# Thresholded attention, layer norms and a top-two mixture of eight experts

A Trainium2 kernel in raw Bass, and a series of changes to it. Each change is traced through the code, then its result is given.

For each of four batches the kernel forms a 512 by 512 similarity matrix, finds a threshold per row, and keeps the sigmoids of the entries that reach it as `A`. PE adds `A` and its transpose in PSUM banks 0 to 3, the vector engine adds the result times `c2` to a scaled `x` in `xb`, and SP stores that as the first part of the output. The scalar engine then writes normalised rows into `rows[b]`, PE computes gate scores, the vector engine's `choose` picks two experts per token, and the pool engine scatters the rows to `routed` by indirect DMA. Afterwards a loop over experts loads 128-row blocks into `xtile`, runs the two-layer network with weights split into high and low parts, and accumulates into the output by DMA. All order between engines comes from hand-placed semaphore counts, and many buffers share bytes between phases.

## The inputs

The reference program's inputs, by name, type and shape:

~~~text
x: float32 [4, 512, 512]
ctx_512: float32 [4, 512, 128]
g_xattn: float32 [1]
g_ffn: float32 [1]
L0_xattn_Wq: float32 [128, 128]
L0_xattn_Wk: float32 [128, 128]
L0_xattn_gamma_raw: float32 []
L0_ffn_gate_w: float32 [8, 512]
L0_ffn_w1: float32 [8, 1024, 512]
L0_ffn_w2: float32 [8, 512, 1024]
L0_ffn_w3: float32 [8, 1024, 512]
~~~

## The kernel

This version passes the check below. Parts that the changes do not touch are left out, as marked.

~~~python
from contextlib import ExitStack
import concourse.bass as bass
from concourse import mybir
F32 = mybir.dt.float32
F32R = mybir.dt.float32r
BF16 = mybir.dt.bfloat16
I8 = mybir.dt.int8
I32 = mybir.dt.int32
U32 = mybir.dt.uint32
ALU = mybir.AluOpType
ACT = mybir.ActivationFunctionType
AX = mybir.AxisListType
P = 128
B, N, D = 4, 512, 512
TOKENS = B * N
TB = N // P
TILES = B * TB
HALF = TILES // 2
KTH = int(N * 0.3)
SIM_SCALE = 1.0 / (32.0 ** 0.5 * 4.0)
EPS = 1e-5
XBUFS = 3
EARLY = 2
E, I = 8, 1024
DC = D // P
IC = I // P
COLS = 512
REGION = TOKENS + P
META = D
ROW = D + E + 1
GROUPS, OPS, OPW = 3, 4, 1024
SEARCH = 4
ON_VECTOR = 2
WINDOW = 8
AIM = KTH - (WINDOW + 1) / 2
ON_POOL = 12
BIG = 3.0e38
W2_BY_ACT = 3
MOST_BLOCKS = 2 * TOKENS // P + E
def build(nc, x, ctxT, wqT, wkT, gateT, weights, gains, out):
    routed = nc.dram_tensor("routed", (E * REGION, ROW), F32).ap()
    x_tiles = x.rearrange("(b i p) d -> b p i d", p=P, i=TB)
    out_tiles = out[0:TOKENS, :].rearrange("(b i p) d -> b p i d", p=P, i=TB)
    w_groups = weights.rearrange("e p (q n) -> e q p n", q=GROUPS)
    stack = ExitStack()
    with stack:
        def sb(name, shape, dt=F32, on=stack):
            return on.enter_context(nc.sbuf_tensor(name, shape, dt))
        def sem(name):
            return stack.enter_context(nc.semaphore(name))
# ... lines 51 to 66 left out
        S = sb("S", [P, TILES, N], F32, part1)
# ... lines 68 to 146 left out
        QT, KT = ([work[:, first + 512 * k:first + 512 * (k + 1)] for k in range(2)] for first in (3072, 4096))
        flags = [work[:, 3072 + 256 * k:3328 + 256 * k].bitcast(BF16) for k in range(ON_VECTOR)]
        signs = [work[:, 3840 + 128 * k:3968 + 128 * k].bitcast(I8) for k in range(2 * (HALF - ON_VECTOR))]
        IN_WORK = (4096 + TB * ROW + 2 * D) // N
        masked = [work[:, N * k:N * (k + 1)] for k in range(IN_WORK)]
        masked += [rows_own[:, :, :].rearrange("p i n -> p (i n)")[:, N * k:N * (k + 1)] for k in range(TILES - IN_WORK)]
        below = [raw[:, 2, TB * D + 128 * k:TB * D + 128 * (k + 1)].bitcast(I8) for k in range(TILES)]
        left_over = masked[TILES - 1]
        A = [work[:, 2048 * k:2048 * (k + 1)].rearrange("p (i n) -> p i n", i=TB) for k in range(2)]
        rows = [rows_own, work[:, 4096:4096 + TB * ROW].rearrange("p (i n) -> p i n", i=TB),
                S[:, :, :].rearrange("p t n -> p (t n)")[:, 0:TB * ROW].rearrange("p (i n) -> p i n", i=TB), rows_own]
        xfT = [work[:, 4096 + TB * ROW + D * k:4096 + TB * ROW + D * (k + 1)] for k in range(2)]
        xb = [xb_own[:, k, :, :] for k in range(XBUFS - 1)] + [raw[:, 2, 0:TB * D].rearrange("p (i n) -> p i n", i=TB)]
        bank = [stack.enter_context(nc.psum_tensor(f"bank{k}", [P, COLS], F32)) for k in range(8)]
        GATE, UP, Y_BANK, X_BANK = (0, 2), (1, 3), 7, 6
        H_BANK = (4, 5)
        scores_ps = bank[6][:, 0:TB * E].rearrange("p (i e) -> p i e", e=E)
# ... lines 164 to 199 left out
        def entry(eng, row, e, least, most):
            return eng.value_load(table[0:1, bass.ds(e + row * E, 1)], min_val=least, max_val=most)
        def blocks(eng, e):
            first = entry(eng, 0, e, 0, MOST_BLOCKS - 1)
            end = entry(eng, 1, e, 1, MOST_BLOCKS)
            return eng.Fori(first, end)
        block = stack.enter_context(nc.Block())
        @block.sync
        def _(sp):
# ... lines 209 to 212 left out
            for b in range(XBUFS):
                sp.dma_start(xb[b][:, :, :], x_tiles[b]).then_inc(x_in[b], 16)
            sp.dma_start(gate_w[:, :, :], gateT).then_inc(gate_in, 16)
            for q in range(2):
                sp.dma_start(raw[:, q, :], w_groups[0, q]).then_inc(raw_in_0[q], 16)
            for b in range(B):
                k = b % XBUFS
                sp.wait_ge(x1_set, TB * (b + 1))
                sp.dma_start(out_tiles[b], xb[k][:, :, :]).then_inc(x1_stored[k], 16)
                if b + XBUFS < B:
                    sp.wait_ge(x1_stored[k], 16)
                    sp.wait_ge(rows_set, TB * (b + 1))
                    sp.dma_start(xb[k][:, :, :], x_tiles[b + XBUFS]).then_inc(x_in[k], 16)
            sp.wait_ge(early_set, 1)
            early = sp.value_load(early_blocks[0:1, 0:1], min_val=0, max_val=TOKENS // P)
            for b in range(B - 1):
                sp.wait_ge(routed_in[b], 16 * 2 * TB)
            def fill_up(e, done):
                at = entry(sp, 4, e, 0, E * REGION - P)
                sp.dma_start(routed[bass.ds(at, P), :], pad[:, :]).then_inc(done, 16)
            with sp.If(early < 1):
                sp.wait_ge(table_set, 1)
                fill_up(0, first_pads_in)
                sp.wait_ge(first_pads_in, 16)
                sp.wait_ge(routed_in[B - 1], 16 * 2 * TB)
            with sp.Else():
                sp.nop()
            sp.dma_start(xtile[:, :], routed[0:P, :]).then_inc(xtile_in, 16)
            sp.wait_ge(x1_stored[XBUFS - 1], 16)
            sp.dma_start(raw[:, 2, :], w_groups[0, 2]).then_inc(raw_in_0[2], 16)
            sp.wait_ge(table_set, 1)
            sp.wait_ge(xtile_in, 16)
            with sp.Fori(0, E) as e:
                fill_up(e, pads_in)
                first = entry(sp, 0, e, 0, MOST_BLOCKS - 1)
                some = entry(sp, 3, e, 1, REGION // P)
                with sp.Fori(0, some) as j:
                    with sp.If(first + j >= 1):
                        sp.wait_ge(pads_in, e * 16 + 16)
                        sp.wait_ge(routed_in[B - 1], 16 * 2 * TB)
                        sp.wait_ge(xtile_free, first + j)
                        sp.dma_start(xtile[:, :], routed[bass.ds(e * REGION + j * P, P), :]).then_inc(xtile_in, 16)
                    with sp.Else():
                        sp.nop()
            end = sp.value_load(table[0:1, 2 * E - 1:2 * E], min_val=1, max_val=MOST_BLOCKS)
            sp.wait_ge(xtile_free, end)
            sp.dma_start(xtile[:, :], routed[0:P, :]).then_inc(xtile_in, 16)
        @block.gpsimd
        def _(pool):
# ... lines 262 to 289 left out
            def then(instruction):
                steps[0] += 1
                instruction.then_inc(pool_step, 1)
                pool.wait_ge(pool_step, steps[0])
            def scales(k, b, stats, done):
                pool.wait_ge(stats, b + 1)
                then(nc.gpsimd.tensor_scalar(ln_v[:, k, b, :], ln_mv[:, k, b, :, 1], EPS, 1.0, ALU.add, ALU.mult))
                then(nc.gpsimd.tensor_tensor(ln_r[:, k, b, :], ln_v[:, k, b, :], rsqrt_pow[:, :], ALU.pow))
                then(nc.gpsimd.tensor_tensor(ln_m[:, k, b, :], ln_r[:, k, b, :], ln_mv[:, k, b, :, 0], ALU.mult))
                if k == 0:
                    nc.gpsimd.tensor_scalar(ln_s[:, b, :], ln_r[:, k, b, :], c1, 1.0, ALU.mult, ALU.add)
                nc.gpsimd.tensor_scalar(ln_o[:, k, b, :], ln_m[:, k, b, :], neg_c1 if k == 0 else -1.0, 1.0,
                                        ALU.mult, ALU.mult).then_inc(done, 1)
            def route(b):
                pool.wait_ge(place_set, b + 1)
                for i in range(TB):
                    for k in range(2):
                        nc.gpsimd.indirect_dma_start(
                            routed, bass.IndirectOffsetOnAxis(ap=place_i[:, b, i, k:k + 1], axis=0),
                            rows[b][:, i, :], None, bounds_check=E * REGION - 1, oob_is_err=True,
                        ).then_inc(routed_in[b], 16)
            pool.wait_ge(gains_set, 1)
            for b in range(EARLY):
                scales(0, b, ln1_stats, ln1_set)
                pool.drain()
                for i in range(TB):
                    nc.gpsimd.tensor_scalar(xb[b][:, i, :], xb[b][:, i, :], ln_s[:, b, i:i + 1],
                                            ln_o[:, 0, b, i:i + 1], ALU.mult, ALU.add).then_inc(base_set, 1)
            for t in range(ON_POOL):
                pool.wait_ge(flagged, t + 1)
                nc.gpsimd.tensor_tensor(masked[t], masked[t], S[:, t, :], ALU.add).then_inc(masked_pool, 1)
            for q in range(2):
                for j in range(OPS):
# ... lines 323 to 334 left out
            pool.wait_ge(xT_set, 2)
            pool.wait_ge(table_set, 1)
            pool.wait_ge(y_added, 16)
            for k in range(XBUFS):
                pool.wait_ge(x1_stored[k], 16 * len(range(k, B, XBUFS)))
            def add_blocks(e):
                with blocks(pool, e) as g:
                    pool.wait_ge(y_set, g + 1)
                    nc.gpsimd.tensor_tensor(y_row[:, :], token_out[:, :], no_shift[:, :], ALU.add)
                    pool.drain()
                    nc.gpsimd.indirect_dma_start(
                        out, bass.IndirectOffsetOnAxis(ap=y_row[:, 0:1], axis=0), y[:, :], None,
                        bounds_check=TOKENS + P - 1, oob_is_err=True, compute_op=ALU.add,
                    ).then_inc(y_added, 16)
            def split_w2(e):
                pool.wait_ge(raw_in[2], e * 16 + 16)
                nc.gpsimd.tensor_tensor(arrived[:, :], no_shift[:, :], no_shift[:, :], ALU.add)
                for j in range(OPS):
                    if j >= W2_BY_ACT:
                        nc.gpsimd.tensor_scalar(w_hi[2][:, j, :], raw[:, 2, j * OPW:(j + 1) * OPW], 1.0, 1.0, ALU.mult, ALU.mult).then_inc(hi_set[2], 1)
                    pool.wait_ge(hi_set[2], e * OPS + OPS + j + 1)
                    nc.gpsimd.tensor_tensor(w_lo[2][:, j, :], raw[:, 2, j * OPW:(j + 1) * OPW], w_hi[2][:, j, :].bitcast(F32),
                                            ALU.subtract).then_inc(lo_set[2], 1)
            with pool.Fori(0, E - 1) as e:
                for q in range(GROUPS):
# ... lines 360 to 367 left out
        def _(pe):
            pe.wait_ge(wqk_in, 32)
            def project(b):
                pe.wait_ge(ctx_in[b], 16)
                nc.tensor.matmul(bank[4 + b % 2 * 2][:, :], wq[:, :], ctx_sb[:, b, :], start=True, stop=True)
                nc.tensor.matmul(bank[5 + b % 2 * 2][:, :], wk[:, :], ctx_sb[:, b, :], start=True, stop=True).then_inc(qk_mm, 1)
            project(0)
            project(1)
            for b in range(B):
                pe.wait_ge(qk_out, b + 1)
                for i in range(TB):
                    if b > 0:
                        pe.wait_ge(sim_out, TB * (b - 1) + i + 1)
                    nc.tensor.matmul(bank[i][:, :], QT[b % 2][:, i * P:(i + 1) * P], KT[b % 2], start=True, stop=True).then_inc(sim_mm, 1)
                if b + 2 < B:
                    project(b + 2)
            pe.wait_ge(settled_set, 1)
            pe.wait_ge(consts, 1)
            nc.tensor.matmul(settled_ps, ones_f[:, :], settled[:, :], start=True, stop=True).then_inc(settled_mm, 1)
            def add_transposed(b, tiles):
                At = A[b % 2]
                pe.wait_ge(A_set, b + 1)
                for i in tiles:
                    if b > 0:
                        pe.wait_ge(x1_set, TB * (b - 1) + i + 1)
                    nc.tensor.matmul(bank[i][:, :], ident[:, :], At[:, i, :], start=True, stop=False)
                    for j in range(TB):
                        last = nc.tensor.matmul(bank[i][:, j * P:(j + 1) * P], At[:, j, i * P:(i + 1) * P],
                                                ident[:, :], start=False, stop=(j == TB - 1))
                    last.then_inc(AA_mm, 1)
            def scores(b):
                if b == 0:
                    pe.wait_ge(gate_in, 16)
                def transpose_tile(i):
                    pe.wait_ge(rows_set, TB * b + i + 1)
                    if TB * b + i >= 2:
                        pe.wait_ge(xfT_out, TB * b + i - 1)
                    for c in range(DC):
                        last = nc.tensor.transpose(bank[4 + i % 2][:, c * P:(c + 1) * P], rows[b][:, i, c * P:(c + 1) * P], ident[:, :])
                    last.then_inc(xfT_mm, 1)
                transpose_tile(0)
                for i in range(TB):
                    if i + 1 < TB:
                        transpose_tile(i + 1)
                    pe.wait_ge(xfT_out, TB * b + i + 1)
                    for c in range(DC):
                        last = nc.tensor.matmul(scores_ps[:, i, :], xfT[i % 2][:, c * P:(c + 1) * P], gate_w[:, c, :],
                                                start=(c == 0), stop=(c == DC - 1))
                    last.then_inc(scores_mm, 1)
            def ranks(b):
                pe.wait_ge(mask_set, b + 1)
                for i in range(TB):
                    nc.tensor.matmul(rank_ps[:, i, :], upper[:, :], mask[:, i, :], start=True, stop=False)
                    for j in range(i):
                        nc.tensor.matmul(rank_ps[:, i, :], ones_b[:, :], mask[:, j, :], start=False, stop=False)
                    last = nc.tensor.matmul(rank_ps[:, i, :], ones_b[:, :], before[:, b, :], start=False, stop=True)
                if b == B - 2:
                    last = nc.tensor.matmul(early_ps, ones_b[:, :], before[:, b + 1, 0:1], start=True, stop=True)
                last.then_inc(rank_mm, 1)
            add_transposed(0, range(TB))
            add_transposed(1, range(TB))
            scores(0)
            for b in range(1, B):
                if b + 1 < B:
                    add_transposed(b + 1, range(TB // 2))
                ranks(b - 1)
                if b + 1 < B:
                    add_transposed(b + 1, range(TB // 2, TB))
                scores(b)
            pe.wait_ge(mask_set, B)
            nc.tensor.matmul(total_ps, ones_b[:, :], before[:, B, :], start=True, stop=True).then_inc(total_mm, 1)
            ranks(B - 1)
            def three(out_ap, hi, lo, hi_w, lo_w, start, stop):
                nc.tensor.matmul(out_ap, hi, hi_w, start=start, stop=False)
                nc.tensor.matmul(out_ap, lo, hi_w, start=False, stop=False)
                return nc.tensor.matmul(out_ap, hi, lo_w, start=False, stop=stop)
            def transpose_x(n):
                pe.wait_ge(xtile_in, n * 16)
                for c in range(DC):
                    last = nc.tensor.transpose(bank[X_BANK][:, c * P:(c + 1) * P], xtile[:, c * P:(c + 1) * P], ident[:, :])
                last.then_inc(xT_mm, 1)
            def first_layer(s, which, c):
                into = (GATE if which == 0 else UP)[s]
                cols = slice(which * COLS, (which + 1) * COLS)
                last = three(bank[into][:, :], xT_hi[:, c, :], xT_lo[:, c, :], w_hi[s][:, c, cols], w_lo[s][:, c, cols],
                             c == 0, c == DC - 1)
                if c == DC - 1:
                    last.then_inc((gate_mm if which == 0 else up_mm)[s], 1)
            def transpose_h(s):
                for c in range(DC):
                    last = nc.tensor.transpose(bank[H_BANK[s]][:, c * P:(c + 1) * P], h[:, s, c * P:(c + 1) * P], ident[:, :])
                last.then_inc(hT_mm[s], 1)
            def second_layer(chunks):
                for k in chunks:
                    s, cols = k // DC, slice(k % DC * P, (k % DC + 1) * P)
                    w_cols = slice(k % 2 * COLS, (k % 2 + 1) * COLS)
                    last = three(bank[Y_BANK][:, :], hT_hi[:, s, cols], hT_lo[:, s, cols], w_hi[2][:, k // 2, w_cols],
                                 w_lo[2][:, k // 2, w_cols], k == 0, k == IC - 1)
                return last
            transpose_x(1)
            pe.wait_ge(table_set, 1)
            with pe.Fori(0, E) as e:
                split = [pe.snap(e * OPS + j + 1) for j in range(OPS)]
# ... lines 471 to 504 left out
        def _(act):
# ... lines 506 to 511 left out
            def projected(b):
                act.wait_ge(qk_mm, b + 1)
                if b >= 2:
                    act.wait_ge(sim_mm, TB * (b - 1))
                nc.scalar.activation(QT[b % 2], bank[4 + b % 2 * 2][:, :], ACT.Copy)
                nc.scalar.activation(KT[b % 2], bank[5 + b % 2 * 2][:, :], ACT.Copy).then_inc(qk_out, 1)
            projected(0)
            projected(1)
            for b in range(B):
                for i in range(TB):
                    act.wait_ge(sim_mm, b * TB + i + 1)
                    nc.scalar.activation(S[:, b * TB + i, :], bank[i][:, :], ACT.Copy).then_inc(sim_out, 1)
                if b + 2 < B:
                    projected(b + 2)
            with act.Fori(0, SEARCH) as k:
                for half in range(2):
                    act.wait_ge(probe_set[half], k + 1)
                    for n in range(ON_VECTOR, HALF):
                        t = half * HALF + n
                        last = nc.scalar.activation(signs[half * (HALF - ON_VECTOR) + n - ON_VECTOR], S[:, t, :], ACT.Sign, bias=probe[:, t, 0:1], scale=-1.0,
                                                    accum_out=act_sum[:, t:t + 1])
                    last.then_inc(act_counted[half], 1)
            def count_masked(t):
                return nc.scalar.activation(below[t], masked[t], ACT.Sign, bias=small[:, 6:7], scale=1.0,
                                            accum_out=act_sum[:, t:t + 1])
            def split_high(q, steps):
                for j in steps:
                    nc.scalar.activation(w_hi[q][:, j, :], raw[:, q, j * OPW:(j + 1) * OPW], ACT.Copy).then_inc(hi_set[q], 1)
# ... lines 540 to 548 left out
            for t in range(ON_POOL // 2, ON_POOL):
                act.wait_ge(masked_pool, t + 1)
                last = count_masked(t)
            last.then_inc(all_counted, 1)
            def sigmoids(b):
                if b >= 2:
                    act.wait_ge(AA_mm, TB * (b - 1))
                act.wait_ge(top8_set, TILES // 2)
                act.wait_ge(all_counted, 1)
                nc.scalar.activation(A[b % 2], S[:, b * TB:(b + 1) * TB, :], ACT.Sigmoid, scale=SIM_SCALE).then_inc(sig_set, 1)
            def xfT_copies(b):
                for i in range(TB):
                    act.wait_ge(xfT_mm, TB * b + i + 1)
                    if TB * b + i >= 2:
                        act.wait_ge(scores_mm, TB * b + i - 1)
                    nc.scalar.activation(xfT[i % 2], bank[4 + i % 2][:, :], ACT.Copy).then_inc(xfT_out, 1)
            def normal_rows(b):
                act.wait_ge(ln2_set, b + 1)
                if b < 2:
                    act.wait_ge(thr_set, 1)
                if b == 2:
                    act.wait_ge(A_set, 2)
                if b == 3:
                    act.wait_ge(routed_in[0], 16 * 2 * TB)
                for i in range(TB):
                    nc.scalar.activation(rows[b][:, i, 0:D], xb[b % XBUFS][:, i, :], ACT.Identity, bias=ln_o[:, 1, b, i:i + 1],
                                         scale=ln_r[:, 1, b, i:i + 1]).then_inc(rows_set, 1)
            def late_base(b):
                act.wait_ge(ln1_set, b + 1)
                for i in range(TB):
                    nc.scalar.activation(xb[b % XBUFS][:, i, :], xb[b % XBUFS][:, i, :], ACT.Identity,
                                         bias=ln_o[:, 0, b, i:i + 1], scale=ln_s[:, b, i:i + 1]).then_inc(base_set, 1)
            def shares(b):
                act.wait_ge(lead_set, b + 1)
                nc.scalar.activation(share[:, :, :], lead[:, :, :], ACT.Sigmoid).then_inc(share_set, 1)
            sigmoids(0)
            sigmoids(1)
            act.wait_ge(raw_in_0[1], 16)
            split_high(1, range(OPS))
            sigmoids(2)
            normal_rows(0)
            xfT_copies(0)
            for b in range(1, B):
                if b + 2 < B:
                    sigmoids(b + 2)
                shares(b - 1)
                normal_rows(b)
                xfT_copies(b)
                if b == 1:
                    late_base(2)
                    late_base(3)
            shares(B - 1)
            nc.scalar.preload_act_table(ACT.Silu)
            act.wait_ge(total_mm, 1)
            act.wait_ge(routed_in[1], 16 * 2 * TB)
            def x_high(n):
                act.wait_ge(xT_mm, n)
                nc.scalar.activation(xT_hi[:, :, :], bank[X_BANK][:, :].rearrange("p (c n) -> p c n", c=DC), ACT.Copy).then_inc(xhi_set, 1)
            def silu(s, nth):
                act.wait_ge(gate_mm[s], nth)
                nc.scalar.activation(act_g[:, s, :], bank[GATE[s]][:, :], ACT.Silu).then_inc(silu_set[s], 1)
            def h_high(s, nth):
                act.wait_ge(hT_mm[s], nth)
                nc.scalar.activation(hT_hi[:, s, :], bank[H_BANK[s]][:, :], ACT.Copy).then_inc(hhi_set[s], 1)
            x_high(1)
            act.wait_ge(raw_in_0[2], 16)
            split_high(2, range(OPS))
            act.wait_ge(table_set, 1)
            with act.Fori(0, E) as e:
                change = entry(act, 2, e, 0, 1 << 20)
# ... lines 619 to 640 left out
        def _(dve):
            V = nc.vector
            def stats(k, b, done):
                for i in range(TB):
                    V.bn_stats(ln_stats[:, i, :], xb[b % XBUFS][:, i, :])
                dve.drain()
                for i in range(TB):
                    last = V.bn_aggr(ln_mv[:, k, b, i, :], ln_stats[:, i, :])
                last.then_inc(done, 1)
                dve.drain()
            def x_stats(b):
                dve.wait_ge(x_in[b % XBUFS], 16 * (b // XBUFS + 1))
                stats(0, b, ln1_stats)
            V.memset(low[:, :, 1], 360.0)
            V.memset(high[:, :, 1], 20.0)
            def first_probes(half):
                ts = slice(half * HALF, (half + 1) * HALF)
                dve.wait_ge(sd_set, half + 1)
                V.scalar_tensor_tensor(probe[:, ts, 0], sim_sd[:, ts], 0.5, sim_mv[:, ts, 0], ALU.mult, ALU.add).then_inc(probe_set[half], 1)
                V.scalar_tensor_tensor(low[:, ts, 0], sim_sd[:, ts], -0.66, sim_mv[:, ts, 0], ALU.mult, ALU.add)
                V.scalar_tensor_tensor(high[:, ts, 0], sim_sd[:, ts], 1.54, sim_mv[:, ts, 0], ALU.mult, ALU.add)
            for b in range(B):
# ... lines 663 to 665 left out
                if b % 2 == 1:
                    dve.drain()
                    for t in range(TB * (b - 1), TB * (b + 1)):
                        last = V.bn_aggr(sim_mv[:, t, :], sim_stats[:, t // TB, t % TB, :])
                    last.then_inc(sim_moments, 1)
                if b == 1:
                    x_stats(0)
# ... lines 673 to 683 left out
            with dve.Fori(0, SEARCH) as k:
                for half in range(2):
# ... lines 686 to 710 left out
                    dve.drain()
                    V.tensor_tensor(probe[:, ts, 0], low[:, ts, 0], frac[:, :], ALU.subtract).then_inc(probe_set[half], 1)
                    dve.drain()
            V.tensor_scalar(in_window[:, :], high[:, :, 1], float(KTH - WINDOW), None, ALU.is_ge)
# ... lines 715 to 720 left out
            for t in range(TILES):
                V.tensor_scalar(masked[t], S[:, t, :], probe[:, t, 0:1], -BIG, ALU.is_ge, ALU.mult).then_inc(flagged, 1)
            dve.drain()
            for t in range(ON_POOL, TILES):
                V.tensor_tensor(masked[t], masked[t], S[:, t, :], ALU.add).then_inc(masked_own, 1)
            for t in range(TILES):
                if t < ON_POOL:
                    dve.wait_ge(masked_pool, t + 1)
                if t == ON_POOL:
                    dve.drain()
                V.max(top8[:, t, :], masked[t]).then_inc(top8_set, 1)
            dve.wait_ge(all_counted, 1)
            V.tensor_scalar(count[:, :], act_sum[:, :], 0.5, float(KTH) - N / 2.0, ALU.mult, ALU.add)
            dve.drain()
            V.tensor_tensor(pick[:, :, :], rank8[:, :, :], count[:, :].unsqueeze(2).to_broadcast([P, TILES, 8]), ALU.is_equal)
            dve.drain()
            V.tensor_reduce(settled[:, :], pick[:, :, :], AX.XY, ALU.add).then_inc(settled_set, 1)
            dve.drain()
            V.tensor_tensor(pick[:, :, :], pick[:, :, :], top8[:, :, :], ALU.mult)
# ... lines 740 to 763 left out
            def mask_A(b):
                dve.wait_ge(sig_set, b + 1)
                for i in range(TB):
                    t = b * TB + i
                    last = V.scalar_tensor_tensor(A[b % 2][:, i, :], S[:, t, :], thr[:, t:t + 1], A[b % 2][:, i, :],
                                                  ALU.is_ge, ALU.mult)
                last.then_inc(A_set, 1)
            def x1(b):
                for i in range(TB):
                    dve.wait_ge(AA_mm, TB * b + i + 1)
                    dve.wait_ge(base_set, TB * b + i + 1)
                    V.scalar_tensor_tensor(xb[b % XBUFS][:, i, :], bank[i][:, :], c2, xb[b % XBUFS][:, i, :],
                                           ALU.mult, ALU.add).then_inc(x1_set, 1)
                dve.drain()
                stats(1, b, ln2_stats)
            def choose(b):
# ... lines 780 to 787 left out
                V.tensor_tensor(lead[:, :, 0], best[:, :, 0], best[:, :, 1], ALU.subtract)
                V.tensor_tensor(lead[:, :, 1], best[:, :, 1], best[:, :, 0], ALU.subtract).then_inc(lead_set, 1)
                dve.drain()
                V.tensor_copy(best_f[:, :, :], best_at[:, :, 0:2])
                dve.drain()
                V.tensor_tensor(chosen[:, :, :, :], expert_no[:, :, :, :], best_f[:, :, :].unsqueeze(3).to_broadcast([P, TB, 2, E]), ALU.is_equal)
                dve.drain()
                V.tensor_tensor(mask[:, :, :], chosen[:, :, 0, :], chosen[:, :, 1, :], ALU.add)
                V.tensor_reduce(mask_sum[:, :], chosen[:, :, :, :].rearrange("p i k e -> p e (i k)"), AX.X, ALU.add)
                dve.drain()
                V.tensor_tensor(before[:, b + 1, :], before[:, b, :], mask_sum[:, :], ALU.add).then_inc(mask_set, 1)
                last_one = b == B - 1
                if last_one:
                    dve.wait_ge(total_mm, 1)
                    V.memset(blk_1[:, :], 1.0)
                    V.tensor_tensor(table_f[:, 4 * E:5 * E], total_ps, region_row[:, 0, :], ALU.add)
                    V.tensor_scalar(blk_f[:, :], total_ps, float(P - 1), None, ALU.add)
                dve.wait_ge(share_set, b + 1)
                V.tensor_scalar(share[:, :, :], share[:, :, :], tanh_f, None, ALU.mult)
                dve.drain()
                V.tensor_tensor(weighed[:, :, :, :], chosen[:, :, :, :], share[:, :, :].unsqueeze(3).to_broadcast([P, TB, 2, E]), ALU.mult)
                if last_one:
                    V.tensor_copy(blk_i[:, :], blk_f[:, :])
                dve.drain()
                V.tensor_tensor(rows[b][:, :, META:META + E], weighed[:, :, 0, :], weighed[:, :, 1, :], ALU.add)
                V.tensor_copy(rows[b][:, :, ROW - 1].bitcast(I32), token_no[:, b * TB:(b + 1) * TB])
                if last_one:
                    V.tensor_single_scalar(blk_j[:, :], blk_i[:, :], 7, ALU.logical_shift_right)
                dve.wait_ge(rank_mm, b + 1)
                V.tensor_tensor(place[:, :, :], rank_ps, region_row[:, :, :], ALU.add)
                dve.drain()
                V.tensor_tensor(place_of[:, :, :, :], chosen[:, :, :, :], place[:, :, :].unsqueeze(2).to_broadcast([P, TB, 2, E]), ALU.mult)
                if last_one:
                    V.tensor_copy(blk_f[:, :], blk_j[:, :])
                dve.drain()
                V.tensor_reduce(place_f[:, :, :], place_of[:, :, :, :], AX.X, ALU.add)
                if last_one:
                    V.tensor_scalar(table_f[:, 3 * E:4 * E], blk_f[:, :], 1.0, None, ALU.max)
                dve.drain()
                V.tensor_copy(place_i[:, b, :, :], place_f[:, :, :]).then_inc(place_set, 1)
                if last_one:
                    V.tensor_tensor_scan(table_f[:, E:2 * E], blk_1[:, :], table_f[:, 3 * E:4 * E], 0.0, ALU.mult, ALU.add)
                    dve.drain()
                    V.tensor_tensor(table_f[:, 0:E], table_f[:, E:2 * E], table_f[:, 3 * E:4 * E], ALU.subtract)
                    V.tensor_scalar(table_f[:, 2 * E:3 * E - 1], table_f[:, E:2 * E - 1], -1.0, None, ALU.add)
                    V.memset(table_f[:, 3 * E - 1:3 * E], float(1 << 16))
                    dve.drain()
                    V.tensor_copy(table[0:1, :], table_f[0:1, :]).then_inc(table_set, 1)
                if b == B - 2:
                    V.tensor_copy(early_i[:, :], early_ps)
                    dve.drain()
                    V.tensor_single_scalar(early_blocks[:, :], early_i[:, :], 7, ALU.logical_shift_right).then_inc(early_set, 1)
            def split_low(q, n, steps):
                for j in steps:
                    dve.wait_ge(hi_set[q], (n - 1) * OPS + j + 1)
                    V.tensor_tensor(w_lo[q][:, j, :], raw[:, q, j * OPW:(j + 1) * OPW], w_hi[q][:, j, :].bitcast(F32),
                                    ALU.subtract).then_inc(lo_set[q], 1)
            mask_A(0)
            mask_A(1)
            x_stats(2)
            x1(0)
            mask_A(2)
            x1(1)
            choose(0)
            x_stats(3)
            mask_A(3)
            for b in range(2, B):
                x1(b)
                choose(b - 1)
            choose(B - 1)
            V.memset(small[:, 5:6], 0.0).then_inc(y_out, 1)
            def x_low(n):
                dve.wait_ge(xhi_set, n)
                V.tensor_copy(meta_next[:, :], xtile[:, META:META + E])
                V.tensor_copy(token_next[:, :], xtile[:, ROW - 1:ROW].bitcast(I32)).then_inc(xtile_free, 1)
                V.tensor_tensor(xT_lo[:, :, :], bank[X_BANK][:, :].rearrange("p (c n) -> p c n", c=DC), xT_hi[:, :, :].bitcast(F32),
                                ALU.subtract).then_inc(xT_set, 1)
            def take_meta():
                dve.drain()
                V.tensor_copy(meta_now[:, :], meta_next[:, :])
                V.tensor_copy(token_now[:, :], token_next[:, :])
                dve.drain()
            def product(s, nth):
                dve.wait_ge(silu_set[s], nth)
                dve.wait_ge(up_mm[s], nth)
                V.tensor_tensor(h[:, s, :], bank[UP[s]][:, :], act_g[:, s, :], ALU.mult).then_inc(h_set[s], 1)
            def h_low(s, nth):
                dve.wait_ge(hhi_set[s], nth)
                V.tensor_tensor(hT_lo[:, s, :], bank[H_BANK[s]][:, :], hT_hi[:, s, :].bitcast(F32), ALU.subtract).then_inc(hT_set[s], 1)
            x_low(1)
            take_meta()
            split_low(2, 1, range(OPS))
            with dve.Fori(0, E) as e:
                change = entry(dve, 2, e, 0, 1 << 20)
                after = dve.snap(e + 2)
                with blocks(dve, e) as g:
# ... lines 884 to 894 left out
                    dve.wait_ge(y_added, g * 16 + 16)
                    V.tensor_scalar(y[:, :], bank[Y_BANK][:, :], meta_now[:, bass.ds(e, 1)], None, ALU.mult).then_inc(y_out, 1)
                    V.tensor_copy(token_out[:, :], token_now[:, :]).then_inc(y_set, 1)
                    take_meta()
                    with dve.If(g == change):
                        split_low(0, after, range(3, OPS))
                        split_low(1, after, range(OPS))
                    with dve.Else():
                        dve.nop()
                    dve.nop()
def kernel(x, ctx_512, g_xattn, g_ffn, L0_xattn_Wq, L0_xattn_Wk, L0_xattn_gamma_raw, L0_ffn_gate_w,
           L0_ffn_w1, L0_ffn_w2, L0_ffn_w3):
    import numpy as np
    import concourse.bacc as bacc
    from concourse.bass_utils import run_bass_kernel_spmd
    def plain(a):
        return np.ascontiguousarray(np.asarray(a))
    w1, w2, w3 = (plain(a) for a in (L0_ffn_w1, L0_ffn_w2, L0_ffn_w3))
    first = np.stack([w1, w3], axis=0).reshape(2, E, 2, COLS, DC, P).transpose(1, 5, 2, 4, 0, 3)
    second = w2.reshape(E, D, IC, P).transpose(0, 3, 2, 1)
    arrays = {
        "x": plain(x).reshape(TOKENS, D),
        "ctxT": plain(plain(ctx_512).transpose(2, 0, 1)),
        "wqT": plain(plain(L0_xattn_Wq).T),
        "wkT": plain(plain(L0_xattn_Wk).T),
        "gateT": plain(plain(L0_ffn_gate_w).T.reshape(DC, P, E).transpose(1, 0, 2)),
        "weights": plain(np.concatenate([first.reshape(E, P, -1), second.reshape(E, P, -1)], axis=2)),
        "gains": plain(np.concatenate([plain(a).reshape(-1) for a in (g_xattn, L0_xattn_gamma_raw, g_ffn)])),
    }
    nc = bacc.Bacc("TRN2", target_bir_lowering=False, num_devices=1)
    aps = [nc.dram_tensor(k, a.shape, mybir.dt.from_np(a.dtype), kind="ExternalInput").ap() for k, a in arrays.items()]
    out = nc.dram_tensor("out", (TOKENS + P, D), F32, kind="ExternalOutput").ap()
    build(nc, *aps, out)
    result = run_bass_kernel_spmd(nc, [arrays], core_ids=[0])
    return result.results[0]["out"][0:TOKENS].reshape(B, N, D)
~~~

## The check

Each version is built for the chip and then run in the instruction-level simulator with its race detector on. The run must end, and the outputs must be finite and agree with the reference within bounds. A version can fail by a data race (a PSUM bank conflict among them), a semaphore race, a deadlock, NaN or inf, wrong values, a read of memory that it has not written, or a refusal by the build. The simulator fills memory that was never written with NaN and refuses most reads of bytes that still belong to an earlier tile.

## Change 1, to the kernel above

~~~diff
--- before.py
+++ after.py
@@ -20,6 +20,7 @@
 SIM_SCALE = 1.0 / (32.0 ** 0.5 * 4.0)
 EPS = 1e-5
 XBUFS = 3
+A_ON_VECTOR = (3,)
 EARLY = 2
 E, I = 8, 1024
 DC = D // P
@@ -390,6 +391,11 @@
                 for i in tiles:
                     if b > 0:
                         pe.wait_ge(x1_set, TB * (b - 1) + i + 1)
+                    if b in A_ON_VECTOR:
+                        for j in range(TB):
+                            last = nc.tensor.transpose(bank[i][:, j * P:(j + 1) * P], At[:, j, i * P:(i + 1) * P], ident[:, :])
+                        last.then_inc(AA_mm, 1)
+                        continue
                     nc.tensor.matmul(bank[i][:, :], ident[:, :], At[:, i, :], start=True, stop=False)
                     for j in range(TB):
                         last = nc.tensor.matmul(bank[i][:, j * P:(j + 1) * P], At[:, j, i * P:(i + 1) * P],
@@ -553,6 +559,7 @@
             def sigmoids(b):
                 if b >= 2:
                     act.wait_ge(AA_mm, TB * (b - 1))
+                    act.wait_ge(x1_set, TB * (b - 2) + 1)
                 act.wait_ge(top8_set, TILES // 2)
                 act.wait_ge(all_counted, 1)
                 nc.scalar.activation(A[b % 2], S[:, b * TB:(b + 1) * TB, :], ACT.Sigmoid, scale=SIM_SCALE).then_inc(sig_set, 1)
@@ -768,7 +775,16 @@
                     last = V.scalar_tensor_tensor(A[b % 2][:, i, :], S[:, t, :], thr[:, t:t + 1], A[b % 2][:, i, :],
                                                   ALU.is_ge, ALU.mult)
                 last.then_inc(A_set, 1)
+            def add_A(b):
+                if b in A_ON_VECTOR:
+                    dve.drain()
+                    for i in range(TB):
+                        dve.wait_ge(base_set, TB * b + i + 1)
+                        V.scalar_tensor_tensor(xb[b % XBUFS][:, i, :], A[b % 2][:, i, :], c2, xb[b % XBUFS][:, i, :],
+                                               ALU.mult, ALU.add)
+                    dve.drain()
             def x1(b):
+                add_A(b)
                 for i in range(TB):
                     dve.wait_ge(AA_mm, TB * b + i + 1)
                     dve.wait_ge(base_set, TB * b + i + 1)
~~~

For batch 3 the tensor engine only transposes the tiles of A into the banks, the vector engine adds A times c2 to xb in a new add_A, and sigmoids gains a wait on x1_set. Two things are to be checked: whether the new x1_set wait in sigmoids can always be met in the vector engine's program order, and whether add_A updates xb only after late_base(3) has finished each tile.

`sigmoids(2)` now waits for `x1_set` at 1 and `sigmoids(3)` for `x1_set` at 5. Each tile of `x1` adds one, so these are the first tiles of `x1(0)` and `x1(1)`. The vector engine runs `x1(0)`, `mask_A(2)`, `x1(1)`, `choose(0)`, `x_stats(3)`, `mask_A(3)`. What needs the blocked sigmoids is `mask_A(2)` (`sig_set` 3) and `mask_A(3)` (`sig_set` 4), and each stands behind the tile waited for. `x1(0)` and `x1(1)` need only `AA_mm` and `base_set` up to 8, from batches 0 and 1. Both waits are met.

The pool engine gives `base_set` 8 counts, `late_base(2)` four and `late_base(3)` four. `add_A(3)` waits for 13 to 16, so count 13 + i includes tile i of `late_base(3)`, the scalar engine's eight being in order. The first `dve.drain()` puts `mask_A(3)` before the reads of `A[1]`; the last puts the updates before `x1` reads `xb[0]`. Each bank holds the transpose alone and `A` is added once, so the sum is unchanged but for rounding.

Verdict: it passes the check.

Result: the version passed the check.

## Change 2, to the kernel above

~~~diff
--- before.py
+++ after.py
@@ -35,7 +35,7 @@
 AIM = KTH - (WINDOW + 1) / 2
 ON_POOL = 12
 BIG = 3.0e38
-W2_BY_ACT = 3
+W2_BY_ACT = 2
 MOST_BLOCKS = 2 * TOKENS // P + E
 def build(nc, x, ctxT, wqT, wkT, gateT, weights, gains, out):
     routed = nc.dram_tensor("routed", (E * REGION, ROW), F32).ap()
@@ -221,7 +221,7 @@
                 sp.dma_start(out_tiles[b], xb[k][:, :, :]).then_inc(x1_stored[k], 16)
                 if b + XBUFS < B:
                     sp.wait_ge(x1_stored[k], 16)
-                    sp.wait_ge(rows_set, TB * (b + 1))
+                    sp.wait_ge(rows_set, b + 1)
                     sp.dma_start(xb[k][:, :, :], x_tiles[b + XBUFS]).then_inc(x_in[k], 16)
             sp.wait_ge(early_set, 1)
             early = sp.value_load(early_blocks[0:1, 0:1], min_val=0, max_val=TOKENS // P)
@@ -396,10 +396,10 @@
                                                 ident[:, :], start=False, stop=(j == TB - 1))
                     last.then_inc(AA_mm, 1)
             def scores(b):
+                pe.wait_ge(rows_set, b + 1)
                 if b == 0:
                     pe.wait_ge(gate_in, 16)
                 def transpose_tile(i):
-                    pe.wait_ge(rows_set, TB * b + i + 1)
                     if TB * b + i >= 2:
                         pe.wait_ge(xfT_out, TB * b + i - 1)
                     for c in range(DC):
@@ -571,8 +571,9 @@
                 if b == 3:
                     act.wait_ge(routed_in[0], 16 * 2 * TB)
                 for i in range(TB):
-                    nc.scalar.activation(rows[b][:, i, 0:D], xb[b % XBUFS][:, i, :], ACT.Identity, bias=ln_o[:, 1, b, i:i + 1],
-                                         scale=ln_r[:, 1, b, i:i + 1]).then_inc(rows_set, 1)
+                    last = nc.scalar.activation(rows[b][:, i, 0:D], xb[b % XBUFS][:, i, :], ACT.Identity,
+                                                bias=ln_o[:, 1, b, i:i + 1], scale=ln_r[:, 1, b, i:i + 1])
+                last.then_inc(rows_set, 1)
             def late_base(b):
                 act.wait_ge(ln1_set, b + 1)
                 for i in range(TB):
@@ -796,43 +797,21 @@
                 V.tensor_reduce(mask_sum[:, :], chosen[:, :, :, :].rearrange("p i k e -> p e (i k)"), AX.X, ALU.add)
                 dve.drain()
                 V.tensor_tensor(before[:, b + 1, :], before[:, b, :], mask_sum[:, :], ALU.add).then_inc(mask_set, 1)
-                last_one = b == B - 1
-                if last_one:
-                    dve.wait_ge(total_mm, 1)
-                    V.memset(blk_1[:, :], 1.0)
-                    V.tensor_tensor(table_f[:, 4 * E:5 * E], total_ps, region_row[:, 0, :], ALU.add)
-                    V.tensor_scalar(blk_f[:, :], total_ps, float(P - 1), None, ALU.add)
                 dve.wait_ge(share_set, b + 1)
                 V.tensor_scalar(share[:, :, :], share[:, :, :], tanh_f, None, ALU.mult)
                 dve.drain()
                 V.tensor_tensor(weighed[:, :, :, :], chosen[:, :, :, :], share[:, :, :].unsqueeze(3).to_broadcast([P, TB, 2, E]), ALU.mult)
-                if last_one:
-                    V.tensor_copy(blk_i[:, :], blk_f[:, :])
                 dve.drain()
                 V.tensor_tensor(rows[b][:, :, META:META + E], weighed[:, :, 0, :], weighed[:, :, 1, :], ALU.add)
                 V.tensor_copy(rows[b][:, :, ROW - 1].bitcast(I32), token_no[:, b * TB:(b + 1) * TB])
-                if last_one:
-                    V.tensor_single_scalar(blk_j[:, :], blk_i[:, :], 7, ALU.logical_shift_right)
                 dve.wait_ge(rank_mm, b + 1)
                 V.tensor_tensor(place[:, :, :], rank_ps, region_row[:, :, :], ALU.add)
                 dve.drain()
                 V.tensor_tensor(place_of[:, :, :, :], chosen[:, :, :, :], place[:, :, :].unsqueeze(2).to_broadcast([P, TB, 2, E]), ALU.mult)
-                if last_one:
-                    V.tensor_copy(blk_f[:, :], blk_j[:, :])
                 dve.drain()
                 V.tensor_reduce(place_f[:, :, :], place_of[:, :, :, :], AX.X, ALU.add)
-                if last_one:
-                    V.tensor_scalar(table_f[:, 3 * E:4 * E], blk_f[:, :], 1.0, None, ALU.max)
                 dve.drain()
                 V.tensor_copy(place_i[:, b, :, :], place_f[:, :, :]).then_inc(place_set, 1)
-                if last_one:
-                    V.tensor_tensor_scan(table_f[:, E:2 * E], blk_1[:, :], table_f[:, 3 * E:4 * E], 0.0, ALU.mult, ALU.add)
-                    dve.drain()
-                    V.tensor_tensor(table_f[:, 0:E], table_f[:, E:2 * E], table_f[:, 3 * E:4 * E], ALU.subtract)
-                    V.tensor_scalar(table_f[:, 2 * E:3 * E - 1], table_f[:, E:2 * E - 1], -1.0, None, ALU.add)
-                    V.memset(table_f[:, 3 * E - 1:3 * E], float(1 << 16))
-                    dve.drain()
-                    V.tensor_copy(table[0:1, :], table_f[0:1, :]).then_inc(table_set, 1)
                 if b == B - 2:
                     V.tensor_copy(early_i[:, :], early_ps)
                     dve.drain()
@@ -855,6 +834,28 @@
                 x1(b)
                 choose(b - 1)
             choose(B - 1)
+            dve.wait_ge(total_mm, 1)
+            V.tensor_tensor(table_f[:, 4 * E:5 * E], total_ps, region_row[:, 0, :], ALU.add)
+            V.tensor_scalar(blk_f[:, :], total_ps, float(P - 1), None, ALU.add)
+            dve.drain()
+            V.tensor_copy(blk_i[:, :], blk_f[:, :])
+            dve.drain()
+            V.tensor_single_scalar(blk_j[:, :], blk_i[:, :], 7, ALU.logical_shift_right)
+            dve.drain()
+            V.tensor_copy(blk_f[:, :], blk_j[:, :])
+            V.memset(blk_1[:, :], 1.0)
+            dve.drain()
+            V.tensor_scalar(table_f[:, 3 * E:4 * E], blk_f[:, :], 1.0, None, ALU.max)
+            dve.drain()
+            V.tensor_tensor_scan(table_f[:, E:2 * E], blk_1[:, :], table_f[:, 3 * E:4 * E], 0.0, ALU.mult, ALU.add)
+            dve.drain()
+            V.tensor_tensor(table_f[:, 0:E], table_f[:, E:2 * E], table_f[:, 3 * E:4 * E], ALU.subtract)
+            V.tensor_scalar(table_f[:, 2 * E:3 * E], table_f[:, E:2 * E], -1.0, None, ALU.add)
+            dve.drain()
+            V.memset(table_f[:, 3 * E - 1:3 * E], float(1 << 16))
+            dve.drain()
+            V.tensor_copy(table[0:1, :], table_f[0:1, :]).then_inc(table_set, 1)
+            dve.drain()
             V.memset(small[:, 5:6], 0.0).then_inc(y_out, 1)
             def x_low(n):
                 dve.wait_ge(xhi_set, n)
~~~

The change makes rows_set count batches, lowers W2_BY_ACT to 2, and moves the building of table from choose to straight-line code after choose(B - 1). Two things are to be checked: whether every wait on rows_set and hi_set[2] asks for a count that implies its data is complete, and whether total_ps still holds the totals when the moved code reads it.

`normal_rows(b)` adds one to `rows_set`, on its fourth activation. The Trainium skill ("PSUM — Partial Sum Buffer") calls ScalarE's queue strict FIFO, so b + 1 covers four tiles. `scores(b)` waits for it ahead of every transpose, and SP waits for 1 before loading `x_tiles[3]` over `xb[0]`. In `split_w2` the pool engine now writes pieces 2 and 3 of four. Its waits for pieces 0 and 1 come before it adds anything for that expert, so those counts are the scalar engine's; its own increments complete the third and fourth.

After `total_mm` PE issues only `ranks(B - 1)` and `transpose_x(1)` before `pe.wait_ge(table_set, 1)`. `ranks(B - 1)` waits only for `mask_set` at 4, already met, so the sound kernel above also lets it run before its read of `total_ps`. With `early < 1`, SP loads `xtile` only after `table_set`, which follows the moved reads; otherwise the kernel above leaves `transpose_x(1)` equally free. `total_ps` therefore lies outside both. In the moved lines a `dve.drain()` separates each write from its reader.

Verdict: it passes the check.

Result: the version passed the check.

## Change 3, on top of change 2

~~~diff
--- before.py
+++ after.py
@@ -35,7 +35,7 @@
 AIM = KTH - (WINDOW + 1) / 2
 ON_POOL = 12
 BIG = 3.0e38
-W2_BY_ACT = 2
+W2_BY_ACT = 3
 MOST_BLOCKS = 2 * TOKENS // P + E
 def build(nc, x, ctxT, wqT, wkT, gateT, weights, gains, out):
     routed = nc.dram_tensor("routed", (E * REGION, ROW), F32).ap()
@@ -221,7 +221,7 @@
                 sp.dma_start(out_tiles[b], xb[k][:, :, :]).then_inc(x1_stored[k], 16)
                 if b + XBUFS < B:
                     sp.wait_ge(x1_stored[k], 16)
-                    sp.wait_ge(rows_set, b + 1)
+                    sp.wait_ge(rows_set, TB * (b + 1))
                     sp.dma_start(xb[k][:, :, :], x_tiles[b + XBUFS]).then_inc(x_in[k], 16)
             sp.wait_ge(early_set, 1)
             early = sp.value_load(early_blocks[0:1, 0:1], min_val=0, max_val=TOKENS // P)
@@ -396,10 +396,10 @@
                                                 ident[:, :], start=False, stop=(j == TB - 1))
                     last.then_inc(AA_mm, 1)
             def scores(b):
-                pe.wait_ge(rows_set, b + 1)
                 if b == 0:
                     pe.wait_ge(gate_in, 16)
                 def transpose_tile(i):
+                    pe.wait_ge(rows_set, TB * b + i + 1)
                     if TB * b + i >= 2:
                         pe.wait_ge(xfT_out, TB * b + i - 1)
                     for c in range(DC):
@@ -571,9 +571,8 @@
                 if b == 3:
                     act.wait_ge(routed_in[0], 16 * 2 * TB)
                 for i in range(TB):
-                    last = nc.scalar.activation(rows[b][:, i, 0:D], xb[b % XBUFS][:, i, :], ACT.Identity,
-                                                bias=ln_o[:, 1, b, i:i + 1], scale=ln_r[:, 1, b, i:i + 1])
-                last.then_inc(rows_set, 1)
+                    nc.scalar.activation(rows[b][:, i, 0:D], xb[b % XBUFS][:, i, :], ACT.Identity, bias=ln_o[:, 1, b, i:i + 1],
+                                         scale=ln_r[:, 1, b, i:i + 1]).then_inc(rows_set, 1)
             def late_base(b):
                 act.wait_ge(ln1_set, b + 1)
                 for i in range(TB):
@@ -797,13 +796,23 @@
                 V.tensor_reduce(mask_sum[:, :], chosen[:, :, :, :].rearrange("p i k e -> p e (i k)"), AX.X, ALU.add)
                 dve.drain()
                 V.tensor_tensor(before[:, b + 1, :], before[:, b, :], mask_sum[:, :], ALU.add).then_inc(mask_set, 1)
+                last_one = b == B - 1
+                if last_one:
+                    dve.wait_ge(total_mm, 1)
+                    V.memset(blk_1[:, :], 1.0)
+                    V.tensor_tensor(table_f[:, 4 * E:5 * E], total_ps, region_row[:, 0, :], ALU.add)
+                    V.tensor_scalar(blk_f[:, :], total_ps, float(P - 1), None, ALU.add)
                 dve.wait_ge(share_set, b + 1)
                 V.tensor_scalar(share[:, :, :], share[:, :, :], tanh_f, None, ALU.mult)
                 dve.drain()
                 V.tensor_tensor(weighed[:, :, :, :], chosen[:, :, :, :], share[:, :, :].unsqueeze(3).to_broadcast([P, TB, 2, E]), ALU.mult)
+                if last_one:
+                    V.tensor_copy(blk_i[:, :], blk_f[:, :])
                 dve.drain()
                 V.tensor_tensor(rows[b][:, :, META:META + E], weighed[:, :, 0, :], weighed[:, :, 1, :], ALU.add)
                 V.tensor_copy(rows[b][:, :, ROW - 1].bitcast(I32), token_no[:, b * TB:(b + 1) * TB])
+                if last_one:
+                    V.tensor_single_scalar(blk_j[:, :], blk_i[:, :], 7, ALU.logical_shift_right)
                 dve.wait_ge(rank_mm, b + 1)
                 V.tensor_tensor(place[:, :, :], rank_ps, region_row[:, :, :], ALU.add)
                 dve.drain()
~~~

The change restores W2_BY_ACT and the per-tile rows_set counting, and puts the first table steps back into choose while the full sequence after choose(B - 1) stays. Two things are to be checked: whether total_ps is intact at both of its reads, and whether the repeated writes of blk_f, blk_i, blk_j and table_f are ordered so that table gets the right values.

`total_ps` is written once, by the matmul that raises `total_mm`, and each of its two reads is a pair of instructions. The first read stands in `choose(3)` behind `dve.wait_ge(total_mm, 1)`, the second after `choose(3)`. `table_set` rises only after the second, so before both reads are done PE can issue just `ranks(B - 1)` and `transpose_x(1)`. The version it starts from reads `total_ps` after `dve.wait_ge(rank_mm, b + 1)`, hence after `ranks(B - 1)` has written, and the added read is earlier, where the kernel above has it. Neither read meets a new writer, and both see the totals.

In `choose(3)` the steps are `blk_f`, a drain, `blk_i`, a drain, `blk_j`, and three more drains follow before `choose(3)` ends. When the second sequence writes these buffers again, no earlier access to them is in flight. It starts from `total_ps` once more: plus 127, shifted right by 7, at least 1, then the scan, with a `dve.drain()` between dependent steps. `table_f[:, 4 * E:5 * E]` receives the same sum twice. `table` is copied once, after the last of these drains, from the second sequence's values.

Verdict: it passes the check.

Result: the version passed the check.

## Change 4, to the kernel above

~~~diff
--- before.py
+++ after.py
@@ -221,7 +221,7 @@
                 sp.dma_start(out_tiles[b], xb[k][:, :, :]).then_inc(x1_stored[k], 16)
                 if b + XBUFS < B:
                     sp.wait_ge(x1_stored[k], 16)
-                    sp.wait_ge(rows_set, TB * (b + 1))
+                    sp.wait_ge(rows_set, b + 1)
                     sp.dma_start(xb[k][:, :, :], x_tiles[b + XBUFS]).then_inc(x_in[k], 16)
             sp.wait_ge(early_set, 1)
             early = sp.value_load(early_blocks[0:1, 0:1], min_val=0, max_val=TOKENS // P)
@@ -396,6 +396,7 @@
                                                 ident[:, :], start=False, stop=(j == TB - 1))
                     last.then_inc(AA_mm, 1)
             def scores(b):
+                pe.wait_ge(rows_set, b + 1)
                 if b == 0:
                     pe.wait_ge(gate_in, 16)
                 def transpose_tile(i):
~~~

The change lowers SP's wait on rows_set before it reloads xb[k] from TB * (b + 1) to b + 1, and adds a wait for b + 1 at the head of scores. Two things are to be checked: whether each tile that scores transposes is complete in rows[b] by then, and whether all reads of xb[0] by normal_rows(0) precede the load of x_tiles[3].

`normal_rows` still adds one to `rows_set` per tile, four per batch. The new wait at the head of `scores(b)` asks for b + 1, while `transpose_tile(i)` keeps `pe.wait_ge(rows_set, TB * b + i + 1)`. The kept count is never lower than the new one, and it reaches its value with tile i of batch b. Each tile that PE transposes is therefore complete, and the added wait decides nothing.

SP reloads a buffer only where `b + XBUFS < B`, that is for b = 0 and k = 0. Its waits there are `x1_set` at 4, `x1_stored[0]` at 16 and now `rows_set` at 1. The first two cover the vector engine's writes and the store's read. The third is met when the first activation of `normal_rows(0)` completes. Activations 1, 2 and 3 still have to read `xb[0][:, i, :]`, and no other wait of SP covers them.

SP then starts the DMA of `x_tiles[3]` into all four tiles of `xb[0]`. The load and the scalar engine's read of tile 1 are unordered, so `rows[0]` can be normalised from batch 3's raw `x`.

Verdict: it fails with a data race.

Result: the version failed with a data race.

~~~text
RaceCondition: Single-core race (core 0)
WRITE(xb_own) without proper synchronization with prior op READ(xb_own) which is Activation instruction #105, but this WRITE is only synchronized with Activation instructions through #104. The current op is SDMA packets on HWDGE queue of SP (qSPDynamicHW) engines 0,1,2,3,4,5,6,7,8,9,10,11,12,13,14,15 (#13 on engine 0).
Prior Instruction I-1297 : ACT Activation out=[dt.float32@rows_own_set+521:[[2084, 128], [1, 512]]] in=[dt.float32@xb_own_set+512:[[4096, 128], [1, 512]], dt.float32@ln_o_set+17:[[32, 128], [1, 1]], dt.float32@ln_r_set+17:[[32, 128], [1, 1]], 0] func=ActivationFunctionType.Identity  update:S[rows_set]++1
[cut]
~~~
